# A change to a kernel

A Trainium2 kernel in raw Bass. Each change is traced through the code before it is run; then its result is given, and at the end why.

## The inputs

The reference program's inputs, by name, type and shape:

~~~text
x: float32 [64, 128, 512]
adj: float32 [64, 128, 128]
L0_gnn_n2e_q_w: float32 [512, 512]
L0_gnn_n2e_q_b: float32 [512]
L0_gnn_n2e_k_w: float32 [512, 512]
L0_gnn_n2e_k_b: float32 [512]
L0_gnn_n2e_v_w: float32 [512, 512]
L0_gnn_n2e_v_b: float32 [512]
L0_gnn_e2n_q_w: float32 [512, 512]
L0_gnn_e2n_q_b: float32 [512]
L0_gnn_e2n_k_w: float32 [512, 512]
L0_gnn_e2n_k_b: float32 [512]
L0_gnn_e2n_v_w: float32 [512, 512]
L0_gnn_e2n_v_b: float32 [512]
L0_gnn_norm1_g: float32 [512]
L0_gnn_norm1_b: float32 [512]
L0_gnn_norm2_g: float32 [512]
L0_gnn_norm2_b: float32 [512]
L0_gnn_norm3_g: float32 [512]
L0_gnn_norm3_b: float32 [512]
L0_gnn_ffn_w1: float32 [2048, 512]
L0_gnn_ffn_b1: float32 [2048]
L0_gnn_ffn_w2: float32 [512, 2048]
L0_gnn_ffn_b2: float32 [512]
~~~

## The kernel

This version passes the check below. Parts that the changes do not touch are left out, as marked.

~~~python
from contextlib import ExitStack
import concourse.bass as bass
from concourse import mybir
P = 128
D = 512
C = D // P
B = 64
T = B * P
GB = 4
GT = GB * P
NG = B // GB
H = 8
HD = D // H
FF = 4 * D
FC = FF // P
# ... lines 16 to 25 left out
PROJ = GB + 2 * C
UNIT = GB * 2
def wait(engine, semaphore, value):
    if isinstance(value, int) and value <= 0:
        return
    engine.wait_ge(semaphore, value)
# ... lines 32 to 50 left out
def starts(group):
    return isinstance(group, int) and group == 0
def ends(group):
    return isinstance(group, int) and group == NG
def whole(group):
    return not (isinstance(group, int) and group >= NG - 1)
def row(vector):
    return vector.rearrange("(a d) -> a d", a=1).to_broadcast([P, D])
def attention_pass(nc, name, query_source, value_source, residual, adjacency, wq, wk, wv, bq, bk, bv,
                   gain, shift, identity_in, out_features, out_tokens):
    own_queries = query_source is not None
    with ExitStack() as ctx:
        def sb(n, shape, dtype=F32):
            return ctx.enter_context(nc.sbuf_tensor(f"{name}_{n}", shape, dtype))
        def sem(n):
            return ctx.enter_context(nc.semaphore(f"{name}_{n}"))
        def bank(n):
            return ctx.enter_context(nc.psum_tensor(f"{name}_{n}", [P, 512], F32))
        wh = {w: sb(f"w{w}_hi", [P, C, D], F32R) for w in "vkq"}
        wl = {w: sb(f"w{w}_lo", [P, C, D], F32R) for w in "vkq"}
        identity = sb("identity", [P, P])
        bias_q = sb("bias_q", [P, C])
        bias_k = sb("bias_k", [P, C])
        bias_v = sb("bias_v", [P, D])
        gain_row = sb("gain_row", [P, D])
        shift_row = sb("shift_row", [P, D])
# ... lines 77 to 79 left out
        source_raw = sb("source_raw", [P, C, GT])
        source_hi = [sb(f"source_hi{p}", [P, C, GT], F32R) for p in range(2)]
        source_lo = [sb(f"source_lo{p}", [P, C, GT], F32R) for p in range(2)]
        if own_queries:
            query_raw = sb("query_raw", [P, C, GT])
# ... lines 85 to 87 left out
        q_lo = sb("q_lo", [P, GT], F32R)
        k_hi = sb("k_hi", [P, 2, GT], F32R)
        k_lo = sb("k_lo", [P, 2, GT], F32R)
        v_part = [[sb(f"v{i}_{p}", [P, GB, D], BF16) for i in range(3)] for p in range(2)]
        v_rest = sb("v_rest", [P, 2, D])
        adj = sb("adj", [P, GB, P])
# ... lines 94 to 101 stand in the diff
        attended = sb("attended", [P, GB, D])
        normed = sb("normed", [P, GB, D])
        stats = sb("stats", [P, GB, 6])
        moments = sb("moments", [P, GB, 2])
        spread = sb("spread", [P, GB])
        rstd = sb("rstd", [P, GB])
        turned = sb("turned", [P, 2, C, P])
        proj_bank = [bank("proj0"), bank("proj1")]
        score_bank = [bank("score0"), bank("score1")]
        pt_bank = [bank("pt0"), bank("pt1")]
# ... lines 112 to 118 stand in the diff
        source_hi_ready, source_ready = sem("source_hi_ready"), sem("source_ready")
        query_hi_ready, query_ready = sem("query_hi_ready"), sem("query_ready")
        projected, proj_hi_ready, proj_split = sem("projected"), sem("proj_hi_ready"), sem("proj_split")
        v_middle_ready, values_ready = sem("v_middle_ready"), sem("values_ready")
        mask_ready = sem("mask_ready")
        scored, masked, exped = sem("scored"), sem("masked"), sem("exped")
        pt_ready, pt_hi_ready, pt_split = sem("pt_ready"), sem("pt_hi_ready"), sem("pt_split")
        weighed, inverted, attended_ready = sem("weighed"), sem("inverted"), sem("attended_ready")
# ... lines 127 to 132 left out
        weight_raw = {"v": attended, "k": normed, "q": tokens}
        source_view = value_source.rearrange("(c p) t -> p c t", p=P)
        query_view = query_source.rearrange("(c p) t -> p c t", p=P) if own_queries else None
# ... lines 136 to 138 left out
        block = ctx.enter_context(nc.Block())
        @block.sync
        def _(sp):
            for w, matrix in (("v", wv), ("k", wk), ("q", wq)):
# ... lines 143 to 154 stand in the diff
                    sp.dma_start(source_raw[:], source_view[:, :, bass.ds((g + 1) * GT, GT)]).then_inc(source_in, 16)
                    wait(sp, mask_ready, g + 1)
                    sp.dma_start(adj[:], adjacency[:, bass.ds((g + 1) * GB, GB), :]).then_inc(adj_in, 16)
                    if own_queries:
                        wait(sp, query_ready, C * g + C)
                        sp.dma_start(query_raw[:], query_view[:, :, bass.ds((g + 1) * GT, GT)]).then_inc(query_in, 16)
                if not ends(g):
                    wait(sp, summed, GB * g)
                    if starts(g):
                        wait(sp, weight_lo, 3)
                    sp.dma_start(tokens[:], residual_view[:, bass.ds(g * GB, GB), :]).then_inc(tokens_in, 16)
                if not starts(g):
                    for b in range(GB):
                        wait(sp, turned_copied, GB * (g - 1) + b + 1)
                        sp.dma_start(out_view[:, :, bass.ds((g - 1) * GT + b * P, P)], turned[:, b % 2]).then_inc(turned_out[b % 2], 16)
                    if out_tokens is not None:
                        wait(sp, shifted, GB * g)
                        sp.dma_start(out_tokens_view[:, bass.ds((g - 1) * GB, GB), :], normed[:]).then_inc(tokens_out, 16)
# ... lines 173 to 178 left out
        def _(act):
            for n, w in enumerate("vkq"):
                act.wait_ge(weights_in[w], 16)
                nc.scalar.copy(wh[w][:], weight_raw[w][:]).then_inc(weight_hi, 1)
                if w == "v":
# ... lines 184 to 190 stand in the diff
                nc.scalar.copy(v_part[parity][0][:, b, :], proj_bank[b % 2][:]).then_inc(proj_hi_ready, 1)
            def key_high(g, u):
                act.wait_ge(projected, PROJ * g + GB + 2 * u + 1)
                nc.scalar.activation(k_hi[0:HD, 0, :], proj_bank[0][0:HD, :], ACT.Identity, bias=bias_k[0:HD, u:u + 1])
                nc.scalar.activation(k_hi[HD:P, 1, :], proj_bank[0][HD:P, :], ACT.Identity,
                                     bias=bias_k[HD:P, u:u + 1]).then_inc(proj_hi_ready, 1)
            def query_high(g, u):
                act.wait_ge(projected, PROJ * g + GB + 2 * u + 2)
                nc.scalar.activation(q_hi[:], proj_bank[1][:], ACT.Identity, bias=bias_q[:, u:u + 1]).then_inc(proj_hi_ready, 1)
            def exponentials(g, u):
# ... lines 201 to 207 stand in the diff
            def copy_turned(g, b):
                act.wait_ge(turned_ready, GB * g + b + 1)
                wait(act, turned_out[b % 2], 16 * (2 * g + b // 2))
                nc.scalar.copy(turned[:, b % 2], turn_bank[:].rearrange("p (c t) -> p c t", c=C)).then_inc(turned_copied, 1)
            def body(g, parity):
                for u in range(C):
                    if u == 0:
# ... lines 215 to 222 left out
                        if not ends(g):
                            value_high(g, parity, 2)
                            if own_queries:
                                act.wait_ge(query_in, 16 * g + 16)
                                wait(act, projected, PROJ * g)
# ... lines 228 to 233 stand in the diff
                        continue
                    if not ends(g):
                        key_high(g, u)
# ... lines 237 to 246 stand in the diff
                    if not ends(g):
                        exponentials(g, u)
            over_groups(act, body)
        @block.gpsimd
        def _(pool):
            nc.gpsimd.memset(half[:], -0.5).then_inc(zeroed, 1)
            nc.gpsimd.memset(pool_scratch[:], 0.0).then_inc(zeroed, 1)
            for c in range(C):
# ... lines 255 to 261 stand in the diff
                nc.gpsimd.tensor_copy(v_part[parity][1][:, b, :], v_rest[:, b % 2, :]).then_inc(v_middle_ready, 1)
                pool.wait_ge(v_middle_ready, GB * g + b + 1)
                nc.gpsimd.tensor_tensor(v_part[parity][2][:, b, :], v_rest[:, b % 2, :], v_part[parity][1][:, b, :],
                                        ALU.subtract).then_inc(values_ready, 1)
            def body(g, parity):
                if not ends(g):
# ... lines 268 to 279 left out
                if whole(g):
                    for c in range(C):
                        pool.wait_ge(source_hi_ready, C * g + C + c + 1)
                        nc.gpsimd.tensor_tensor(source_lo[1 - parity][:, c, :], source_raw[:, c, :],
                                                source_hi[1 - parity][:, c, :].bitcast(F32), ALU.subtract).then_inc(source_ready, 1)
                if not starts(g):
                    for b in range(GB):
                        pool.wait_ge(centred, GB * (g - 1) + b + 1)
                        nc.gpsimd.tensor_tensor(normed[:, b, :], normed[:, b, :], gain_row[:], ALU.mult).then_inc(gained, 1)
# ... lines 289 to 294 stand in the diff
            over_groups(pool, body)
        @block.vector
        def _(dve):
            nc.vector.memset(k_hi[HD:P, 0, :].bitcast(F32), 0.0).then_inc(zeroed, 1)
            nc.vector.memset(k_hi[0:HD, 1, :].bitcast(F32), 0.0).then_inc(zeroed, 1)
            nc.vector.memset(k_lo[HD:P, 0, :].bitcast(F32), 0.0).then_inc(zeroed, 1)
            nc.vector.memset(k_lo[0:HD, 1, :].bitcast(F32), 0.0).then_inc(zeroed, 1)
# ... lines 302 to 308 stand in the diff
                wait(dve, values_ready, GB * g + b - 1)
                nc.vector.tensor_tensor(v_rest[:, b % 2, :], proj_bank[b % 2][:], v_part[parity][0][:, b, :],
                                        ALU.subtract).then_inc(proj_split, 1)
            def key_low(g, u):
                dve.wait_ge(proj_hi_ready, PROJ * g + GB + 2 * u + 1)
                nc.vector.scalar_tensor_tensor(k_lo[0:HD, 0, :], proj_bank[0][0:HD, :], bias_k[0:HD, u:u + 1],
# ... lines 315 to 321 left out
            def mask_and_maximum(g, u):
                if u == 0:
                    dve.wait_ge(mask_ready, g + 1)
                for h in range(2):
                    gate(dve, scored, 2 * (C * g + u) + h + 1, dve_scratch[:, h:h + 1])
                    for j in range(4):
                        nc.vector.tensor_tensor_reduce(
                            out=probs[:, 4 * h + j, :], in0=score_bank[h][:, j * P:(j + 1) * P],
                            in1=mask[:, 2 * h + j // 2, :], scale=-SCALE, scalar=LARGEST, op0=ALU.add, op1=ALU.min,
                            accum_out=minus_max[:, 4 * h + j:4 * h + j + 1]).then_inc(masked, 1)
            def transposed_low(g, u, h):
                dve.wait_ge(pt_hi_ready, 2 * (C * g + u) + h + 1)
                nc.vector.tensor_tensor(pt_lo[:, 4 * h:4 * h + 4, :], pt_bank[h][:].rearrange("p (j i) -> p j i", j=4),
# ... lines 335 to 347 stand in the diff
                    dve.wait_ge(attended_ready, C * g + C)
                    if out_tokens is not None:
                        wait(dve, tokens_out, 16 * g)
                dve.wait_ge(biased, GB * g + b + 1)
                wait(dve, turned_ready, GB * g)
                nc.vector.tensor_tensor(normed[:, b, :], attended[:, b, :], tokens[:, b, :], ALU.add).then_inc(summed, 1)
                dve.wait_ge(summed, GB * g + b + 1)
                nc.vector.bn_stats(stats[:, b, :], normed[:, b, :]).then_inc(stats_ready, 1)
                gate(dve, stats_ready, GB * g + b + 1, dve_scratch[:, 2 + b:3 + b])
                nc.vector.bn_aggr(moments[:, b, :], stats[:, b, :]).then_inc(moments_ready, 1)
            def centre(g):
                dve.wait_ge(rstd_ready, g + 1)
                for b in range(GB):
                    nc.vector.tensor_scalar(normed[:, b, :], normed[:, b, :], moments[:, b, 0:1], rstd[:, b:b + 1],
                                            ALU.subtract, ALU.mult).then_inc(centred, 1)
            def body(g, parity):
                for u in range(C):
                    if u == 0:
                        if not ends(g):
                            dve.wait_ge(adj_in, 16 * g + 16)
                            wait(dve, masked, UNIT * C * g)
                            nc.vector.tensor_scalar(mask[:], adj[:], 0.0, MASKED, ALU.is_le, ALU.mult).then_inc(mask_ready, 1)
                            value_rest(g, parity, 0)
                        if not starts(g):
                            transposed_low(g - 1, C - 1, 0)
                        if not ends(g):
# ... lines 374 to 434 stand in the diff
                        pe.wait_ge(query_ready, C * g + C)
# ... lines 436 to 443 stand in the diff
                    for i in range(2):
                        b = 2 * h + i
                        products = parts([q[:, b * P:(b + 1) * P] for q in (q_hi, q_lo)],
                                         [k[:, :, b * P:(b + 1) * P] for k in (k_hi, k_lo)])
                        for n, (q, k) in enumerate(products):
                            last = nc.tensor.matmul(
                                score_bank[h][:, 2 * i * P:2 * (i + 1) * P].rearrange("p (s j) -> p s j", s=2), q, k,
                                start=(n == 0), stop=(n == 2))
                    last.then_inc(scored, 1)
            def transposes(g, u, h):
                pe.wait_ge(exped, UNIT * (C * g + u) + 4 * (h + 1))
# ... lines 455 to 475 stand in the diff
                for c in range(C):
# ... lines 477 to 513 stand in the diff
    with ExitStack() as ctx:
        def sb(n, shape, dtype=F32):
            return ctx.enter_context(nc.sbuf_tensor(f"{name}_{n}", shape, dtype))
        def sem(n):
            return ctx.enter_context(nc.semaphore(f"{name}_{n}"))
        def bank(n):
            return ctx.enter_context(nc.psum_tensor(f"{name}_{n}", [P, 512], F32))
        w1_hi, w1_lo = (sb(f"w1_{s}", [P, C, FF], F32R) for s in ("hi", "lo"))
        w2_hi, w2_lo = (sb(f"w2_{s}", [P, FC, D], F32R) for s in ("hi", "lo"))
        bias_1 = sb("bias_1", [P, FC])
        bias_2 = sb("bias_2", [P, D])
        gain_row = sb("gain_row", [P, D])
        shift_row = sb("shift_row", [P, D])
# ... lines 527 to 529 left out
        source_raw = sb("source_raw", [P, C, GT])
        source_hi = [sb(f"source_hi{p}", [P, C, GT], F32R) for p in range(2)]
# ... lines 532 to 534 left out
        hidden_lo = sb("hidden_lo", [P, 2, GT], F32R)
        tokens = sb("tokens", [P, GB, D])
        x_tile = sb("x_tile", [P, 2, D])
        stats = sb("stats", [P, GB, 6])
        moments = sb("moments", [P, GB, 2])
        spread = sb("spread", [P, GB])
# ... lines 541 to 547 stand in the diff
        zeroed, weight_hi, weight_lo = sem("zeroed"), sem("weight_hi"), sem("weight_lo")
        source_hi_ready, source_ready = sem("source_hi_ready"), sem("source_ready")
        raised, activated, hidden_hi_ready, hidden_ready = sem("raised"), sem("activated"), sem("hidden_hi_ready"), sem("hidden_ready")
        lowered, biased, summed = sem("lowered"), sem("biased"), sem("summed")
        stats_ready, moments_ready = sem("stats_ready"), sem("moments_ready")
        spread_ready, rstd_ready, centred = sem("spread_ready"), sem("rstd_ready"), sem("centred")
        gained, shifted, topped = sem("gained"), sem("shifted"), sem("topped")
        stored = sem("stored")
        source_view = source.rearrange("(c p) t -> p c t", p=P)
        nodes_view = nodes.rearrange("(b p) d -> p b d", p=P)
        x_view = x.rearrange("(b p) d -> p b d", p=P)
# ... lines 559 to 579 stand in the diff
                    sp.dma_start(source_raw[:], source_view[:, :, bass.ds((g + 1) * GT, GT)]).then_inc(source_in, 16)
                if not starts(g):
                    for b in range(GB):
                        n = GB * (g - 1) + b
                        if b >= 2:
                            sp.wait_ge(topped, GB * (g - 1) + b - 1)
                        sp.dma_start(x_tile[:, b % 2, :], x_view[:, (g - 1) * GB + b, :] if isinstance(g, int)
                                     else x_view[:, bass.ds((g - 1) * GB + b, 1), :].rearrange("p b d -> p (b d)")).then_inc(x_in[b % 2], 16)
                    wait(sp, centred, 2 * GB * g)
                    sp.dma_start(out_view[:, bass.ds((g - 1) * GB, GB), :], tokens[:]).then_inc(stored, 16)
                if not ends(g):
                    wait(sp, stored, 16 * g)
                    sp.dma_start(tokens[:], nodes_view[:, bass.ds(g * GB, GB), :]).then_inc(tokens_in, 16)
            over_groups(sp, body)
# ... lines 594 to 605 stand in the diff
                nc.scalar.copy(hidden_hi[:, c % 2, :], hidden[:, c % 2, :]).then_inc(hidden_hi_ready, 1)
            def body(g, parity):
                for c in range(FC):
                    if not ends(g):
                        act.wait_ge(raised, FC * g + c + 1)
                        wait(act, hidden_ready, FC * g + c - 1)
# ... lines 612 to 617 stand in the diff
                        nc.scalar.copy(source_hi[1 - parity][:, c - 8, :], source_raw[:, c - 8, :]).then_inc(source_hi_ready, 1)
            over_groups(act, body)
        @block.gpsimd
        def _(pool):
# ... lines 622 to 635 left out
            def body(g, parity):
                if not starts(g):
                    inverse_spread(g - 1, 0)
                    for b in range(GB):
                        n = GB * (g - 1) + b + 1
                        pool.wait_ge(centred, 2 * GB * (g - 1) + b + 1)
                        nc.gpsimd.tensor_tensor(tokens[:, b, :], tokens[:, b, :], gain_row[:], ALU.mult).then_inc(gained, 1)
                        pool.wait_ge(gained, n)
                        nc.gpsimd.tensor_tensor(tokens[:, b, :], tokens[:, b, :], shift_row[:], ALU.add).then_inc(shifted, 1)
                        pool.wait_ge(shifted, n)
                        pool.wait_ge(x_in[b % 2], 16 * (2 * (g - 1) + b // 2 + 1))
                        nc.gpsimd.tensor_tensor(tokens[:, b, :], tokens[:, b, :], x_tile[:, b % 2, :], ALU.add).then_inc(topped, 1)
                    inverse_spread(g - 1, 1)
                if whole(g):
                    for c in range(C):
                        pool.wait_ge(source_hi_ready, C * g + C + c + 1)
                        nc.gpsimd.tensor_tensor(source_lo[1 - parity][:, c, :], source_raw[:, c, :],
                                                source_hi[1 - parity][:, c, :].bitcast(F32), ALU.subtract).then_inc(source_ready, 1)
                if not ends(g):
                    pool.wait_ge(tokens_in, 16 * g + 16)
                    for b in range(GB):
                        nc.gpsimd.tensor_tensor(tokens[:, b, :], tokens[:, b, :], bias_2[:], ALU.add).then_inc(biased, 1)
# ... lines 658 to 666 stand in the diff
                gate(dve, stats_ready, n, dve_scratch[:, b:b + 1])
                nc.vector.bn_aggr(moments[:, b, :], stats[:, b, :]).then_inc(moments_ready, 1)
            def centre(g, norm):
                dve.wait_ge(rstd_ready, 2 * g + norm + 1)
                for b in range(GB):
                    nc.vector.tensor_scalar(tokens[:, b, :], tokens[:, b, :], moments[:, b, 0:1], rstd[:, b:b + 1],
                                            ALU.subtract, ALU.mult).then_inc(centred, 1)
            def body(g, parity):
                for c in range(FC):
                    if not ends(g):
                        dve.wait_ge(hidden_hi_ready, FC * g + c + 1)
# ... lines 678 to 683 stand in the diff
                            dve.wait_ge(lowered, GB * (g - 1) + b + 1)
                            dve.wait_ge(biased, GB * (g - 1) + b + 1)
                            nc.vector.tensor_tensor(tokens[:, b, :], down_bank[b][:], tokens[:, b, :], ALU.add).then_inc(summed, 1)
# ... lines 687 to 695 left out
                            moments_of(g - 1, 1, b)
                    if c == 13:
                        centre(g - 1, 1)
# ... lines 699 to 710 stand in the diff
                                           [s[parity][:, k, :] for s in (source_hi, source_lo)])]
                for i, (w, s) in enumerate(products):
# ... lines 713 to 718 stand in the diff
                for b in range(GB):
                    products = parts([h[:, c % 2, b * P:(b + 1) * P] for h in (hidden_hi, hidden_lo)],
                                     [w[:, c, :] for w in (w2_hi, w2_lo)])
                    for i, (h, w) in enumerate(products):
                        last = nc.tensor.matmul(down_bank[b][:], h, w, start=(c == 0 and i == 0), stop=(c == FC - 1 and i == 2))
                    if c == FC - 1:
                        last.then_inc(lowered, 1)
            def body(g, parity):
                for c in range(FC):
                    if not ends(g):
                        up(g, parity, c)
                    if c > 0 and not ends(g):
                        down(g, c - 1)
                    if c == 0 and not starts(g):
                        down(g - 1, FC - 1)
# ... lines 734 to 738 left out
def kernel(**inputs):
# ... lines 740 to 749 left out
    adj = np.asarray(inputs["adj"])
# ... lines 751 to 781 left out
~~~

## The check

Each version is built for the chip and then run in the instruction-level simulator with its race detector on. The run must end, and the outputs must be finite and agree with the reference within bounds. A version can fail by a data race, a semaphore race, a deadlock, NaN or inf, wrong values, a read of memory that it has not written, or a refusal by the build. The simulator fills memory that was never written with NaN and refuses most reads of bytes that still belong to an earlier tile.

## Change 1, to the kernel above

~~~diff
--- before.py
+++ after.py
@@ -94,8 +94,8 @@
         mask = sb("mask", [P, GB, P])
         probs = sb("probs", [P, UNIT, P])
         minus_max = sb("minus_max", [P, UNIT])
-        row_sum = sb("row_sum", [P, UNIT])
-        row_inverse = sb("row_inverse", [P, UNIT])
+        row_sum = sb("row_sum", [P, 2, UNIT])
+        row_inverse = sb("row_inverse", [P, 2, UNIT])
         pt_hi = sb("pt_hi", [P, UNIT, P], F16)
         pt_lo = sb("pt_lo", [P, UNIT, P], F16)
         tokens = sb("tokens", [P, GB, D])
@@ -112,7 +112,7 @@
         out_bank = bank("out")
         turn_bank = bank("turn")
         weights_in = {w: sem(f"weight_{w}_in") for w in "vkq"}
-        constants_in = sem("constants_in")
+        constants_in, rows_in = sem("constants_in"), sem("rows_in")
         source_in, query_in, adj_in, tokens_in = sem("source_in"), sem("query_in"), sem("adj_in"), sem("tokens_in")
         weight_hi, weight_lo = sem("weight_hi"), sem("weight_lo")
         zeroed = sem("zeroed")
@@ -143,12 +143,13 @@
                 sp.dma_start(weight_raw[w][:], matrix.rearrange("(c p) n -> p c n", p=P)).then_inc(weights_in[w], 16)
                 if w == "v":
                     sp.dma_start(source_raw[:], source_view[:, :, 0:GT]).then_inc(source_in, 16)
-            for tile, data in ((identity[:], identity_in), (bias_q[:], bq), (bias_k[:], bk), (bias_v[:], row(bv)),
-                               (gain_row[:], row(gain)), (shift_row[:], row(shift))):
-                sp.dma_start(tile, data).then_inc(constants_in, 16)
-            sp.dma_start(adj[:], adjacency[:, 0:GB, :]).then_inc(adj_in, 16)
-            if own_queries:
-                sp.dma_start(query_raw[:], query_view[:, :, 0:GT]).then_inc(query_in, 16)
+                    for tile, data in ((identity[:], identity_in), (bias_q[:], bq), (bias_k[:], bk)):
+                        sp.dma_start(tile, data).then_inc(constants_in, 16)
+                    sp.dma_start(adj[:], adjacency[:, 0:GB, :]).then_inc(adj_in, 16)
+                if w == "k" and own_queries:
+                    sp.dma_start(query_raw[:], query_view[:, :, 0:GT]).then_inc(query_in, 16)
+            for tile, data in ((bias_v[:], row(bv)), (gain_row[:], row(gain)), (shift_row[:], row(shift))):
+                sp.dma_start(tile, data).then_inc(rows_in, 16)
             def body(g, parity):
                 if whole(g):
                     wait(sp, source_ready, C * g + C)
@@ -184,7 +185,7 @@
                     act.wait_ge(source_in, 16)
                     for c in range(C):
                         nc.scalar.copy(source_hi[0][:, c, :], source_raw[:, c, :]).then_inc(source_hi_ready, 1)
-            act.wait_ge(constants_in, 6 * 16)
+            act.wait_ge(constants_in, 3 * 16)
             act.wait_ge(zeroed, 6)
             def value_high(g, parity, b):
                 act.wait_ge(projected, PROJ * g + b + 1)
@@ -201,7 +202,7 @@
                 for j in range(UNIT):
                     act.wait_ge(masked, UNIT * (C * g + u) + j + 1)
                     nc.scalar.activation(probs[:, j, :], probs[:, j, :], ACT.Exp, bias=minus_max[:, j:j + 1], scale=-1.0,
-                                         accum_out=row_sum[:, j:j + 1]).then_inc(exped, 1)
+                                         accum_out=row_sum[:, u % 2, j:j + 1]).then_inc(exped, 1)
             def transposed_high(g, u, h):
                 act.wait_ge(pt_ready, 2 * (C * g + u) + h + 1)
                 nc.scalar.copy(pt_hi[:, 4 * h:4 * h + 4, :], pt_bank[h][:].rearrange("p (j i) -> p j i", j=4)).then_inc(pt_hi_ready, 1)
@@ -228,6 +229,10 @@
                                 for c in range(C):
                                     nc.scalar.copy(query_hi[:, c, :], query_raw[:, c, :]).then_inc(query_hi_ready, 1)
                             value_high(g, parity, 3)
+                            if whole(g):
+                                act.wait_ge(source_in, 16 * g + 32)
+                                for c in range(C):
+                                    nc.scalar.copy(source_hi[1 - parity][:, c, :], source_raw[:, c, :]).then_inc(source_hi_ready, 1)
                             key_high(g, 0)
                             query_high(g, 0)
                             exponentials(g, 0)
@@ -237,10 +242,6 @@
                         transposed_high(g, u - 1, 0)
                         query_high(g, u)
                         transposed_high(g, u - 1, 1)
-                    if u == 1 and whole(g):
-                        act.wait_ge(source_in, 16 * g + 32)
-                        for c in range(C):
-                            nc.scalar.copy(source_hi[1 - parity][:, c, :], source_raw[:, c, :]).then_inc(source_hi_ready, 1)
                     if u >= 2 and not starts(g):
                         copy_turned(g - 1, 2 * (u - 2))
                         copy_turned(g - 1, 2 * (u - 2) + 1)
@@ -255,7 +256,6 @@
                 pool.wait_ge(source_hi_ready, c + 1)
                 nc.gpsimd.tensor_tensor(source_lo[0][:, c, :], source_raw[:, c, :], source_hi[0][:, c, :].bitcast(F32),
                                         ALU.subtract).then_inc(source_ready, 1)
-            pool.wait_ge(constants_in, 6 * 16)
             pool.wait_ge(zeroed, 6)
             def value_low(g, parity, b):
                 pool_gate(pool, proj_split, PROJ * g + b + 1, pool_scratch)
@@ -289,6 +289,8 @@
                         pool.wait_ge(gained, GB * (g - 1) + b + 1)
                         nc.gpsimd.tensor_tensor(normed[:, b, :], normed[:, b, :], shift_row[:], ALU.add).then_inc(shifted, 1)
                 if not ends(g):
+                    if starts(g):
+                        pool.wait_ge(rows_in, 3 * 16)
                     pool.wait_ge(tokens_in, 16 * g + 16)
                     for b in range(GB):
                         nc.gpsimd.tensor_tensor(tokens[:, b, :], tokens[:, b, :], bias_v[:], ALU.add).then_inc(biased, 1)
@@ -302,7 +304,7 @@
             for n, w in enumerate("vkq"):
                 dve.wait_ge(weight_hi, n + 1)
                 nc.vector.tensor_tensor(wl[w][:], weight_raw[w][:], wh[w][:].bitcast(F32), ALU.subtract).then_inc(weight_lo, 1)
-            dve.wait_ge(constants_in, 6 * 16)
+            dve.wait_ge(constants_in, 3 * 16)
             dve.wait_ge(zeroed, 6)
             def value_rest(g, parity, b):
                 dve.wait_ge(proj_hi_ready, PROJ * g + b + 1)
@@ -335,13 +337,13 @@
                                         pt_hi[:, 4 * h:4 * h + 4, :], ALU.subtract).then_inc(pt_split, 1)
             def divide(g, u):
                 dve.wait_ge(exped, UNIT * (C * g + u + 1))
-                nc.vector.reciprocal(row_inverse[:], row_sum[:]).then_inc(inverted, 1)
+                nc.vector.reciprocal(row_inverse[:, u % 2, :], row_sum[:, u % 2, :]).then_inc(inverted, 1)
                 dve.wait_ge(inverted, C * g + u + 1)
                 dve.wait_ge(weighed, C * g + u + 1)
                 nc.vector.tensor_tensor(
                     attended[:, :, u * P:(u + 1) * P].rearrange("p b (h d) -> p b h d", h=2),
                     out_bank[:].rearrange("p (b h d) -> p b h d", b=GB, h=2),
-                    row_inverse[:].rearrange("p (b h o) -> p b h o", b=GB, o=1).to_broadcast([P, GB, 2, HD]),
+                    row_inverse[:, u % 2, :].rearrange("p (b h o) -> p b h o", b=GB, o=1).to_broadcast([P, GB, 2, HD]),
                     ALU.mult).then_inc(attended_ready, 1)
             def sum_and_stats(g, b):
                 if b == 0:
@@ -374,61 +376,60 @@
                             value_rest(g, parity, 1)
                         if not starts(g):
                             transposed_low(g - 1, C - 1, 1)
-                            divide(g - 1, C - 1)
                         if not ends(g):
                             value_rest(g, parity, 2)
                         if not starts(g):
+                            divide(g - 1, C - 1)
                             sum_and_stats(g - 1, 0)
+                            sum_and_stats(g - 1, 1)
                         if not ends(g):
                             value_rest(g, parity, 3)
                         if not starts(g):
-                            sum_and_stats(g - 1, 1)
+                            sum_and_stats(g - 1, 2)
+                            sum_and_stats(g - 1, 3)
                         if not ends(g):
                             key_low(g, 0)
                             query_low(g, 0)
                             mask_and_maximum(g, 0)
-                        continue
-                    if not ends(g):
+                        if not starts(g):
+                            centre(g - 1)
+                    elif not ends(g):
                         key_low(g, u)
                         transposed_low(g, u - 1, 0)
-                    if u == 1 and not starts(g):
-                        sum_and_stats(g - 1, 2)
-                    if not ends(g):
                         query_low(g, u)
                         transposed_low(g, u - 1, 1)
-                    if u == 1 and not starts(g):
-                        sum_and_stats(g - 1, 3)
-                    if not ends(g):
+                        mask_and_maximum(g, u)
                         divide(g, u - 1)
-                        mask_and_maximum(g, u)
-                    if u == 1 and not starts(g):
-                        centre(g - 1)
             over_groups(dve, body)
         @block.tensor
         def _(pe):
-            pe.wait_ge(constants_in, 6 * 16)
+            pe.wait_ge(constants_in, 3 * 16)
             pe.wait_ge(zeroed, 6)
             def parts(a, b):
                 return ((a[0], b[0]), (a[0], b[1]), (a[1], b[0]))
-            def project(g, n, products):
-                wait(pe, proj_split, PROJ * g + n - 1)
-                for i, (stationary, moving) in enumerate(products):
-                    last = nc.tensor.matmul(proj_bank[n % 2][:], stationary, moving, start=(i == 0), stop=(i == len(products) - 1))
-                last.then_inc(projected, 1)
+            def project(g, n, products, chunks=range(C)):
+                if chunks[0] == 0:
+                    wait(pe, proj_split, PROJ * g + n - 1)
+                for c in chunks:
+                    for i, (stationary, moving) in enumerate(products(c)):
+                        last = nc.tensor.matmul(proj_bank[n % 2][:], stationary, moving, start=(c == 0 and i == 0),
+                                                stop=(c == C - 1 and i == 2))
+                if chunks[-1] == C - 1:
+                    last.then_inc(projected, 1)
             def values(g, parity, b):
                 if b == 0:
                     pe.wait_ge(source_ready, C * g + C)
                     if starts(g):
                         pe.wait_ge(weight_lo, 1)
                 x = [s[parity] for s in (source_hi, source_lo)]
-                project(g, b, [(s[:, c, b * P:(b + 1) * P], w[:, c, :]) for c in range(C)
-                               for s, w in parts(x, (wh["v"], wl["v"]))])
-            def keys(g, parity, u):
+                project(g, b, lambda c: parts([s[:, c, b * P:(b + 1) * P] for s in x],
+                                              [w[:, c, :] for w in (wh["v"], wl["v"])]))
+            def keys(g, parity, u, chunks=range(C)):
                 if starts(g) and u == 0:
                     pe.wait_ge(weight_lo, 2)
                 x = [s[parity] for s in (source_hi, source_lo)]
-                project(g, GB + 2 * u, [(w[:, c, u * P:(u + 1) * P], s[:, c, :]) for c in range(C)
-                                        for s, w in parts(x, (wh["k"], wl["k"]))])
+                project(g, GB + 2 * u, lambda c: parts([w[:, c, u * P:(u + 1) * P] for w in (wh["k"], wl["k"])],
+                                                       [s[:, c, :] for s in x]), chunks)
             def queries(g, parity, u):
                 if u == 0:
                     if own_queries:
@@ -436,8 +437,8 @@
                     if starts(g):
                         pe.wait_ge(weight_lo, 3)
                 x = (query_hi, query_lo) if own_queries else [s[parity] for s in (source_hi, source_lo)]
-                project(g, GB + 2 * u + 1, [(w[:, c, u * P:(u + 1) * P], s[:, c, :]) for c in range(C)
-                                            for s, w in parts(x, (wh["q"], wl["q"]))])
+                project(g, GB + 2 * u + 1, lambda c: parts([w[:, c, u * P:(u + 1) * P] for w in (wh["q"], wl["q"])],
+                                                           [s[:, c, :] for s in x]))
             def scores(g, u):
                 pe.wait_ge(proj_split, PROJ * g + GB + 2 * u + 2)
                 for h in range(2):
@@ -455,21 +456,22 @@
                 for j in range(4):
                     last = nc.tensor.transpose(pt_bank[h][:, j * P:(j + 1) * P], probs[:, 4 * h + j, :], identity[:])
                 last.then_inc(pt_ready, 1)
-            def weigh(g, parity, u):
-                if u == 0:
+            def weigh(g, parity, u, h):
+                if u == 0 and h == 0:
                     pe.wait_ge(values_ready, GB * g + GB)
-                wait(pe, attended_ready, C * g + u)
-                for h in range(2):
-                    pe.wait_ge(pt_split, 2 * (C * g + u) + h + 1)
-                    for j in range(4):
-                        b, column = 2 * h + j // 2, u * P + (j % 2) * HD
-                        v = [part[:, b, column:column + HD] for part in v_part[parity]]
-                        hi, lo = pt_hi[:, 4 * h + j, :], pt_lo[:, 4 * h + j, :]
-                        out = out_bank[:, (4 * h + j) * HD:(4 * h + j + 1) * HD]
-                        products = ((hi, v[0]), (hi, v[1]), (hi, v[2]), (lo, v[0]), (lo, v[1]))
-                        for n, (p, value) in enumerate(products):
-                            last = nc.tensor.matmul(out, p, value, start=(n == 0), stop=(n == len(products) - 1))
-                last.then_inc(weighed, 1)
+                if h == 0:
+                    wait(pe, attended_ready, C * g + u)
+                pe.wait_ge(pt_split, 2 * (C * g + u) + h + 1)
+                for j in range(4):
+                    b, column = 2 * h + j // 2, u * P + (j % 2) * HD
+                    v = [part[:, b, column:column + HD] for part in v_part[parity]]
+                    hi, lo = pt_hi[:, 4 * h + j, :], pt_lo[:, 4 * h + j, :]
+                    out = out_bank[:, (4 * h + j) * HD:(4 * h + j + 1) * HD]
+                    products = ((hi, v[0]), (hi, v[1]), (hi, v[2]), (lo, v[0]), (lo, v[1]))
+                    for n, (p, value) in enumerate(products):
+                        last = nc.tensor.matmul(out, p, value, start=(n == 0), stop=(n == len(products) - 1))
+                if h == 1:
+                    last.then_inc(weighed, 1)
             def turn(g, b):
                 pe.wait_ge(shifted, GB * g + b + 1)
                 wait(pe, turned_copied, GB * g + b)
@@ -477,37 +479,40 @@
                     last = nc.tensor.transpose(turn_bank[:, c * P:(c + 1) * P], normed[:, b, c * P:(c + 1) * P], identity[:])
                 last.then_inc(turned_ready, 1)
             def body(g, parity):
+                if not ends(g):
+                    values(g, parity, 0)
+                if not starts(g):
+                    transposes(g - 1, C - 1, 0)
+                if not ends(g):
+                    values(g, parity, 1)
+                if not starts(g):
+                    transposes(g - 1, C - 1, 1)
+                if not ends(g):
+                    values(g, parity, 2)
+                if not starts(g):
+                    weigh(g - 1, 1 - parity, C - 1, 0)
+                    weigh(g - 1, 1 - parity, C - 1, 1)
+                if not ends(g):
+                    values(g, parity, 3)
+                    keys(g, parity, 0)
+                    queries(g, parity, 0)
                 for u in range(C):
-                    if u == 0:
-                        if not ends(g):
-                            values(g, parity, 0)
-                        if not starts(g):
-                            transposes(g - 1, C - 1, 0)
-                        if not ends(g):
-                            values(g, parity, 1)
-                        if not starts(g):
-                            transposes(g - 1, C - 1, 1)
-                            weigh(g - 1, 1 - parity, C - 1)
-                        if not ends(g):
-                            values(g, parity, 2)
-                            values(g, parity, 3)
-                            keys(g, parity, 0)
-                            queries(g, parity, 0)
-                            scores(g, 0)
-                        continue
-                    if not ends(g):
-                        keys(g, parity, u)
+                    if u > 0 and not ends(g):
+                        keys(g, parity, u, range(1, C))
                         transposes(g, u - 1, 0)
                         queries(g, parity, u)
                         transposes(g, u - 1, 1)
+                        weigh(g, parity, u - 1, 0)
                     if u >= 2 and not starts(g):
                         turn(g - 1, 2 * (u - 2))
                     if not ends(g):
-                        weigh(g, parity, u - 1)
+                        if u < C - 1:
+                            keys(g, parity, u + 1, range(1))
+                        scores(g, u)
+                        if u > 0:
+                            weigh(g, parity, u - 1, 1)
                     if u >= 2 and not starts(g):
                         turn(g - 1, 2 * (u - 2) + 1)
-                    if not ends(g):
-                        scores(g, u)
             over_groups(pe, body)
 def feed_forward_pass(nc, source, nodes, x, w1, b1, w2, b2, gain, shift, out):
     name = "ffn"
@@ -541,7 +546,6 @@
         rstd = sb("rstd", [P, GB])
         up_bank = [bank(f"up{i}") for i in range(2)]
         down_bank = [bank(f"down{i}") for i in range(GB)]
-        NW = 8
         weights_in = [sem(f"weights_in{i}") for i in range(2)]
         constants_in, source_in, tokens_in = sem("constants_in"), sem("source_in"), sem("tokens_in")
         x_in = [sem("x_in0"), sem("x_in1")]
@@ -559,21 +563,26 @@
         out_view = out.rearrange("(b p) d -> p b d", p=P)
         w1_view = w1.rearrange("(c p) n -> p c n", p=P)
         w2_view = w2.rearrange("(c p) n -> p c n", p=P)
-        weight_raw = [tokens, source_raw]
-        weight_parts = ([(w1_view[:, :, n * D:(n + 1) * D], w1_hi[:, :, n * D:(n + 1) * D], w1_lo[:, :, n * D:(n + 1) * D])
-                         for n in range(4)]
-                        + [(w2_view[:, n * C:(n + 1) * C, :], w2_hi[:, n * C:(n + 1) * C, :], w2_lo[:, n * C:(n + 1) * C, :])
-                           for n in range(4)])
+        pieces = []
+        for n in range(FC // 4):
+            for k in range(0, C, 2):
+                pieces.append([w[:, k:k + 2, n * D:(n + 1) * D] for w in (w1_view, w1_hi, w1_lo)])
+            for k in range(4 * n, 4 * n + 4, 2):
+                pieces.append([w[:, k:k + 2, :] for w in (w2_view, w2_hi, w2_lo)])
+        AHEAD = 4
+        weight_raw = [tokens[:, 0:2, :], tokens[:, 2:4, :]]
         block = ctx.enter_context(nc.Block())
         @block.sync
         def _(sp):
-            for n, (matrix, _, _) in enumerate(weight_parts):
+            for n, (matrix, _, _) in enumerate(pieces):
                 wait(sp, weight_lo, n - 1)
-                sp.dma_start(weight_raw[n % 2][:], matrix).then_inc(weights_in[n % 2], 16)
-            for tile, data in ((bias_1[:], b1), (bias_2[:], row(b2)), (gain_row[:], row(gain)), (shift_row[:], row(shift))):
-                sp.dma_start(tile, data).then_inc(constants_in, 16)
-            sp.wait_ge(weight_lo, NW)
-            sp.dma_start(source_raw[:], source_view[:, :, 0:GT]).then_inc(source_in, 16)
+                sp.dma_start(weight_raw[n % 2], matrix).then_inc(weights_in[n % 2], 16)
+                if n == 0:
+                    sp.dma_start(source_raw[:], source_view[:, :, 0:GT]).then_inc(source_in, 16)
+                if n == 1:
+                    for tile, data in ((bias_1[:], b1), (bias_2[:], row(b2)), (gain_row[:], row(gain)), (shift_row[:], row(shift))):
+                        sp.dma_start(tile, data).then_inc(constants_in, 16)
+            sp.wait_ge(weight_lo, len(pieces))
             def body(g, parity):
                 if whole(g):
                     wait(sp, source_ready, C * g + C)
@@ -594,12 +603,15 @@
             sp.wait_ge(stored, 16 * NG)
         @block.scalar
         def _(act):
-            for n, (_, hi, _) in enumerate(weight_parts):
+            def weight_high(n):
                 act.wait_ge(weights_in[n % 2], 16 * (n // 2 + 1))
-                nc.scalar.copy(hi, weight_raw[n % 2][:]).then_inc(weight_hi, 1)
+                nc.scalar.copy(pieces[n][1], weight_raw[n % 2]).then_inc(weight_hi, 1)
+            weight_high(0)
             act.wait_ge(source_in, 16)
             for c in range(C):
                 nc.scalar.copy(source_hi[0][:, c, :], source_raw[:, c, :]).then_inc(source_hi_ready, 1)
+            for n in range(1, AHEAD):
+                weight_high(n)
             act.wait_ge(constants_in, 4 * 16)
             def hidden_high(g, c):
                 act.wait_ge(activated, FC * g + c + 1)
@@ -612,6 +624,8 @@
                         nc.scalar.activation(hidden[:, c % 2, :], up_bank[c % 2][:], ACT.Gelu,
                                              bias=bias_1[:, c:c + 1]).then_inc(activated, 1)
                         hidden_high(g, c)
+                        if starts(g) and AHEAD + c < len(pieces):
+                            weight_high(AHEAD + c)
                     if 8 <= c < 8 + C and whole(g):
                         if c == 8:
                             act.wait_ge(source_in, 16 * g + 32)
@@ -658,9 +672,12 @@
             over_groups(pool, body)
         @block.vector
         def _(dve):
-            for n, (_, hi, lo) in enumerate(weight_parts):
+            def weight_low(n):
+                _, hi, lo = pieces[n]
                 dve.wait_ge(weight_hi, n + 1)
-                nc.vector.tensor_tensor(lo, weight_raw[n % 2][:], hi.bitcast(F32), ALU.subtract).then_inc(weight_lo, 1)
+                nc.vector.tensor_tensor(lo, weight_raw[n % 2], hi.bitcast(F32), ALU.subtract).then_inc(weight_lo, 1)
+            for n in range(AHEAD):
+                weight_low(n)
             def moments_of(g, norm, b):
                 n = 2 * GB * g + GB * norm + b + 1
                 nc.vector.bn_stats(stats[:, b, :], tokens[:, b, :]).then_inc(stats_ready, 1)
@@ -678,6 +695,8 @@
                         nc.vector.tensor_tensor(hidden_lo[:, c % 2, :], hidden[:, c % 2, :], hidden_hi[:, c % 2, :].bitcast(F32),
                                                 ALU.subtract).then_inc(hidden_ready, 1)
                     if starts(g):
+                        if AHEAD + c < len(pieces):
+                            weight_low(AHEAD + c)
                         continue
                     if c == 0:
                         for b in range(GB):
@@ -699,12 +718,13 @@
             over_groups(dve, body)
         @block.tensor
         def _(pe):
-            pe.wait_ge(weight_lo, NW)
             def parts(a, b):
                 return ((a[0], b[0]), (a[0], b[1]), (a[1], b[0]))
             def up(g, parity, c):
                 if c == 0:
                     pe.wait_ge(source_ready, C * g + C)
+                if starts(g) and c % 4 == 0:
+                    pe.wait_ge(weight_lo, c + 2)
                 wait(pe, activated, FC * g + c - 1)
                 products = [p for k in range(C)
                             for p in parts([w[:, k, c * P:(c + 1) * P] for w in (w1_hi, w1_lo)],
@@ -713,6 +733,8 @@
                     last = nc.tensor.matmul(up_bank[c % 2][:], w, s, start=(i == 0), stop=(i == len(products) - 1))
                 last.then_inc(raised, 1)
             def down(g, c):
+                if starts(g) and c % 4 == 0:
+                    pe.wait_ge(weight_lo, c + 4)
                 pe.wait_ge(hidden_ready, FC * g + c + 1)
                 if c == 0:
                     wait(pe, summed, GB * g)
~~~

### Trace

1. The hunks, in order.
- `row_sum` and `row_inverse` become `[P, 2, UNIT]`; a semaphore `rows_in` appears.
- SP prologue (attention): `identity`, `bias_q`, `bias_k` and `adj` move behind the "v" weights, `query_raw` behind "k", and the three row tiles go to `rows_in`.
- ACT, DVE and PE wait `constants_in` at 48. Pool drops that wait and gains `rows_in` at 48.
- ACT: the `source_hi[1 - parity]` copy moves from u == 1 to u == 0. `exponentials` and `divide` index slot `u % 2`.
- DVE: `divide`, `sum_and_stats` and `centre` are reordered; `mask_and_maximum(g, u)` now precedes `divide(g, u - 1)`.
- PE: `project` takes chunks, and `keys(u + 1)` chunk 0 is issued before `scores(u)`. `weigh` is split by h (`out_bank`).
- Feed-forward: weights come in 16 `pieces` through two halves of `tokens`. Four are prepared ahead, the rest inside `body(0)`. SP, ACT, DVE and PE waits on `weight_lo`, `weight_hi`, `weights_in` and `source_in` are affected.

2. Constants. Three DMAs add 16 each to `constants_in`, and the waits ask for 48, the full sum. The printed readers of `bias_v`, `gain_row` and `shift_row` are on Pool; `bias_v` is first read at g = 0, behind `pool.wait_ge(rows_in, 3 * 16)`, and the gain and shift reads come at g >= 1, later in Pool's program. This closes.

3. Row sums. Could `exponentials(g, u)` overwrite a slot before `divide(g, u - 2)` reads it? ACT waits `masked` for u. On DVE, `divide(g, u - 2)` comes before `mask_and_maximum(g, u)`, and DVE itself waits `inverted` there, so the reciprocal is complete. For g, u = 1 the old reader is `divide(g - 1, 3)`, in u = 0 before the mask. Closed.

4. Mask before divide. The removed ordering was `divide`'s wait on `exped` ahead of the mask's writes to `probs` and `minus_max`. `transposed_low(g, u - 1, 1)` still precedes the mask. It waits `pt_hi_ready`, which follows `pt_ready`, which follows PE's transposes, which wait `exped` at `UNIT * (C * g + u - 1) + 8`. All exponentials and transposes of u - 1 are therefore done. Closed.

5. Split keys. `keys(g, u + 1, range(1))` has n = GB + 2u + 2 and waits `proj_split` at PROJ*g + GB + 2u + 1, which is `key_low(g, u)`; bank 0 is then free. Nothing else writes `proj_bank[0]` before chunks 1 to 3; scores, weigh and turn use other banks, and the Trainium skill states that `first_mm` clears bits only in its own bank. `projected` is raised by the last chunk, after `scores(g, u)`, so `key_high(g, u + 1)` cannot overwrite `k_hi` early; TensorE matmuls complete in program order. Closed.

6. Split weigh. h = 0 waits `attended_ready` at C*g + u, so `out_bank` is free. Each column slice finishes its own group, so the next slice's start costs nothing. `transposes(u, h)` follows `weigh(u - 1, h)`, which waited `pt_split`, so `pt_bank` and `pt_hi` are free. For g >= 1, `weigh(g - 1, 1 - parity, 3, ...)` waits `divide(g - 1, 2)`, which DVE reaches at u = 3 of g - 1 after `scores`. No cycle.

7. ACT's source copy at u == 0. `value_high(g, parity, 3)` waits `projected` at PROJ*g + 4, so every projection of g - 1 has read `source_hi[1 - parity]`. The DMA for g + 1 needs only `source_ready` C*g + C and the end of SP's `body(g - 1)`, whose `turned_copied` counts ACT has already supplied. `centre(g - 1)` at u == 0 needs `rstd_ready`; all four statistics precede it on DVE. Lines 268 to 279 of Pool are left out. The printed parts show no cycle.

8. Feed-forward counts. `pieces` has 4 * 4 = 16 entries; w1 columns of n are pieces 4n and 4n + 1, w2 chunks are 4n + 2 and 4n + 3. `up` at c = 4 waits 6 (pieces 4, 5), and c = 12 waits 14. `down` at c = 4 waits 8 (pieces 6, 7). Coverage is right. For the raw slot, piece n waits `weight_lo` n - 1, so piece n - 2 is finished. Each half of `tokens` is `[P, 2, D]`, matching each piece. Closed.

9. First trips of `body(0)`. The prologue converts pieces 0 to 3. At c, ACT runs `weight_high(4 + c)` after `hidden_high`, and DVE `weight_low(4 + c)` after `hidden_ready`. `up(0, 4)` needs count 6, given at c = 1. Trips 0 to 7 convert pieces 4 to 11, giving `weight_lo` = 12.

10. Middle trip, c = 8, g = 0. ACT runs `weight_high(12)`. Then `if 8 <= c < 8 + C and whole(g)` holds, because 0 < NG - 1 = 15, and `act.wait_ge(source_in, 16 * g + 32)` asks for 32. Who raises `source_in` to 32? The prologue's DMA at n == 0 gives 16. The second is `sp.dma_start(source_raw[:], source_view[:, :, bass.ds((g + 1) * GT, GT)])` in SP's `body(0)`. Before it stands the whole pieces loop and `sp.wait_ge(weight_lo, len(pieces))`, which asks for 16.

11. Can `weight_lo` reach 16 without ACT passing c = 8? With piece 12, DVE reaches 13. SP issues piece 14 on count 13, then for n = 15 waits `weight_lo` 14. That count needs `weight_low(13)`, which waits `weight_hi` 14, raised by `weight_high(13)` at ACT's c = 9. ACT is held at c = 8. SP therefore never leaves its pieces loop, never issues the second source load, and ACT never leaves c = 8.

12. Could another source break the circle? The prologue's ACT loop stops at n = 3 (`range(1, AHEAD)`), and only ACT raises `weight_hi`, by the printed lines. Before the change, all weights were converted ahead of `body`, so the wait on `weight_lo` did not depend on a body trip. The body of `over_groups` is left out, but `starts(g)` takes only the plain integer 0; if no such call came, pieces 4 to 15 would never be converted, and SP would stall too.

13. Weighing. The attention hunks close where printed. The feed-forward cycle SP (n = 15) → DVE `weight_low(13)` → ACT c = 9 → `source_in` 32 → SP is met on every schedule, and no earlier fault was found. The forecast is a hang in the feed-forward pass.

Verdict before the run: it deadlocks (chance of passing: 3 in 100).

### Result

The version deadlocked.

~~~text
DeadlockException: Deadlock detected!
simulate(): machine quiescent with 64 timeline(s) still parked — deadlock:
  core 0 I-11472: parked on SemWait { wait: SyncWait { sync_type: semaphore, id: 199, ant_name: Some("ffn_weight_lo"), wait_mode: sem_ge_imm, wait_value: Some(14), wait_reg: None }, receive_overhead_ns: 0 }
  core 0 I-11711: parked on SemWait { wait: SyncWait { sync_type: semaphore, id: 193, ant_name: Some("ffn_source_in"), wait_mode: sem_ge_imm, wait_value: Some(32), wait_reg: None }, receive_overhead_ns: 8 }
  core 0 I-12278: parked on SemWait { wait: SyncWait { sync_type: semaphore, id: 200, ant_name: Some("ffn_source_hi_ready"), wait_mode: sem_ge_imm, wait_value: Some(5), wait_reg: None }, receive_overhead_ns: 35 }
[cut]
~~~

## Trying a fix

Steps 10 and 11 found it: `ffn_weight_lo` 14 is the wait before piece 15, `ffn_source_in` 32 is ACT at c = 8, and `ffn_source_hi_ready` 5 is Pool behind it. The second source load must be issued inside the pieces loop.

~~~diff
--- before.py
+++ after.py
@@ -583,7 +583,10 @@
                     for tile, data in ((bias_1[:], b1), (bias_2[:], row(b2)), (gain_row[:], row(gain)), (shift_row[:], row(shift))):
                         sp.dma_start(tile, data).then_inc(constants_in, 16)
+                if n == AHEAD:
+                    sp.wait_ge(source_ready, C)
+                    sp.dma_start(source_raw[:], source_view[:, :, GT:2 * GT]).then_inc(source_in, 16)
             sp.wait_ge(weight_lo, len(pieces))
             def body(g, parity):
-                if whole(g):
+                if whole(g) and not starts(g):
                     wait(sp, source_ready, C * g + C)
                     sp.dma_start(source_raw[:], source_view[:, :, bass.ds((g + 1) * GT, GT)]).then_inc(source_in, 16)
~~~

At n = 4 SP waits `source_ready` 4, so the first contents of `source_raw` are fully read, then raises `source_in` to 32 without needing any later piece. Group 0 skips its old load, so the counts for g >= 1 stay. The new wait rests on Pool's prologue, whose left-out start likely needs no load beyond those already issued. The remaining risk is a later fault hidden by the hang, since the rest of the pass had not run. Chance of passing: 87 in 100.

The patched version passed the check.

The patched version passed with one-time preparation still inside the first group's trips; it was not run on a chip. The patch cures the fault. In it the loads of piece 5 and later stand behind `sp.wait_ge(source_ready, C)`. "must be issued inside the pieces loop" is too strong: `AHEAD = 8`, by the printed counts, would convert piece 15 at c = 7, before ACT waits for 32; that was not run. The forecast guessed at Pool's left-out start.

## Why change 1 failed

The rule comes from the code: a wait passes only after its increments, and here each increment sits behind the other's wait.

The passing kernel converted all weights before `body`, so the count of `weight_lo` never depended on a body trip.

A chip would hang too (not run): the Trainium skill's page on debugging hangs lists unsatisfiable semaphore waits as a cause.

The trace in hindsight. The trace's forecast of a hang was right, and by the real cause. Steps 10 and 11 decided it, and both hold. Step 7 rested partly on Pool's left-out lines, and step 12 on the left-out body of `over_groups`. The patched version passes with the attention hunks unchanged, which settles the doubts of steps 2 to 7 for this check; no run tested those hunks one by one.

To carry over. When one-time preparation moves from a prologue into loop trips, list every wait in those trips and check that its increment does not stand, directly or through other queues, behind preparation that comes only after that wait.
